# A change to a kernel

A Trainium2 kernel in raw Bass. Each change is traced through the code before it is run; then its result is given, and at the end why.

## The kernel

This version passes the check below. Parts that the changes do not touch are left out, as marked.

~~~python
from contextlib import ExitStack
import concourse.bass as bass
from concourse import mybir
ALU = mybir.AluOpType
ACT = mybir.ActivationFunctionType
AX = mybir.AxisListType
F32 = mybir.dt.float32
F16 = mybir.dt.float16
I32 = mybir.dt.int32
U16 = mybir.dt.uint16
U32 = mybir.dt.uint32
P = 128
WS = 64.0
CS = 1.0 / 16.0
EPS = 1e-5
def layer_kernel(nc, x, w_att, w_bias, w_bo, w_shared, w_expert, out):
    B, L, D = x.shape
    NT = B * L // P
    TB = L // P
    KC = D // P
# ... lines 21 to 23 left out
    FS = w_shared.shape[2] // KC
    NP = FS // (2 * P)
    FE = w_expert.shape[2] // (2 * KC + D // P)
    FC = FE // P
    W1 = KC * 2 * FE
    HALF = P // 2
    NPAIR = E // 2
    NBLK = ((2 * NT * P + E * (HALF - 1)) // HALF + 1) // 2
    NBP = NBLK + 2
    PAIRS = (2 * NT * P // HALF - 3 * E) // 4
    NPB = 2 * PAIRS
    NS = NBLK - NPB
# ... lines 36 to 42 stand in the diff
    NX = 4
    NY = 8
    NA = 3
    AW = w_att.shape[1]
    xrows = nc.dram_tensor("x_rows", (E * CAP + P, RW), U16, kind="Internal").ap()
    xv = x.rearrange("b (t p) d -> b p t d", p=P)
    out_rows = out.rearrange("b l d -> (b l) d")
    outv = out.rearrange("b (t p) d -> b p t d", p=P)
    with ExitStack() as ctx:
# ... lines 52 to 59 left out
        EW = w_expert.shape[2]
# ... lines 61 to 81 left out
        row_f = sb("row_f", [P, 1])
# ... lines 83 to 113 left out
        sg = [sb(f"sg{n}", [P, 512]) for n in range(2)]
        ab = [sb(f"ab{n}", [P, 512]) for n in range(2)]
        ah = [sb(f"ah{n}", [P, 512], F16) for n in range(NP)]
        al = [sb(f"al{n}", [P, 512], F16) for n in range(NP)]
        bT, bK, bV, bQ, bG, bU, bD, bR = (bank(n) for n in ("bT", "bK", "bV", "bQ", "bG", "bU", "bD", "bR"))
# ... lines 119 to 133 left out
        place_at, late, no_rows = sb("place_at", [P, 1]), sb("late", [P, 1]), sb("no_rows", [P, 1])
        half_i, half_f = sb("half_i", [P, NPAIR + 1], I32), sb("half_f", [P, NPAIR + 1])
        upper = sb("upper", [P, 2])
        at_slot = sb("at_slot", [P, 6])
        mix_at, mix_thr, mix_past = (sb(n, [P, NPAIR]) for n in ("mix_at", "mix_thr", "mix_past"))
        slot_w = sb("slot_w", [P, 3, NPAIR + 1])
# ... lines 140 to 148 left out
        bexp_c, past, sign, score, pad_f = (plan[:, n * NBP:(n + 1) * NBP] for n in range(5))
# ... lines 150 to 156 left out
        pad_i = sb("pad_i", [P, NBP], I32)
# ... lines 158 to 167 left out
        dst_row = sb("dst_row", [P, NBP], I32)
# ... lines 169 to 171 left out
        xg = [work[:, 2 + n // 2, n % 2, :].bitcast(F16).rearrange("p (c l) -> p c l", l=P) for n in range(NX)]
        xg_pair = [work[:, 2 + n, :, :].rearrange("p k l -> p (k l)").bitcast(F16).rearrange("p (t c l) -> p c t l", t=2, l=P) for n in range(NX // 2)]
        ar_h, ar_l = ([ws_h[:, m, n * FE:(n + 1) * FE] for n in range(NA)] for m in range(2))
        aT_h, aT_l = ([ws_l[:, m, n * FE:(n + 1) * FE].rearrange("p (c l) -> p c l", l=P) for n in range(NA)] for m in range(2))
        lent = stage[:].bitcast(F16)
        lent_up = lent[:, 0:2 * W1].rearrange("p (s n) -> p s n", s=2)
        lent_down = lent[:, 2 * W1:2 * EW].rearrange("p (c s n) -> p c s n", s=2, n=D)
        ya = [xs[:, n, :] for n in range(NY)]
        cs_row = sg[1][0:1, 0:P]
        names = """x0_in x1_in x2_in x_in att_k_in att_k_hi att_k_lo att_v_in att_v_hi att_v_lo att_in bias_in bo_in up_in gate_in down_in
            ex_in0 ex_in1 ex_in2 att_hi att_lo sh_hi sh_lo ex_hi ex_lo
            const_pool const_dve bias_done out_saved
            first0 first1 ln1_step pln ln2_step mv1_done ve1 ve2 pln2 float_done pow1 pow2 norm1_done norm2_done xn1 xn2 xbo0 xbo1 cs_row t2 h2_turned l2_turned
            t1 h1_done l1_done xT1_in h2_done l2_done xT2_in
            k_ps v_ps q_ps ek_done rk_done eq_done rq_done
            phik_done kv_done kvs_done phiq_done cx_done cxh_done cxl_done wo_ps x1_done
            g_ps u_ps sg_done a_done ah_done al_done d_ps x2_done
# ... lines 189 to 195 stand in the diff
            steps = [(lhs_h, rhs_h), (lhs_l, rhs_h), (lhs_h, rhs_l)]
            for s, (a, b) in enumerate(steps):
                for c in range(n):
                    ins = pe.matmul(dst, a(c), b(c), start=s == 0 and c == 0, stop=s == 2 and c == n - 1)
            return ins
        FOUR = (4, 7)
        def part_of_step(i, k):
            return 3 * (i - 3) + sum(n < i for n in FOUR) + k - (1 if i < B and i not in FOUR else 0)
        def expert_part(p, lo):
            e, j = p // 3, p % 3
            if j < 2:
                half = slice(j * W1 // 2, (j + 1) * W1 // 2)
# ... lines 208 to 210 left out
        def shared_part(m, h, w):
            half = FS // 2
            cols = slice(h * half, (h + 1) * half)
            src = stage_sh[:, m * KC * FS:(m + 1) * KC * FS]
# ... lines 215 to 217 left out
        ON_DVE = 4
# ... lines 219 to 233 left out
        def down_bank(i):
            return bT if i == B - 1 else bD
        def rows_in(b):
            return S[f"xg_in{b % NX}"], sum(32 if n in MIXED else 16 for n in range(b % NX, b + 1, NX))
# ... lines 238 to 244 stand in the diff
            return (b - NS) % 2
        def pair_of(b):
            return (b - NS) // 2
        def result_bank(b):
            return (bV, bQ)[pair_of(b) % 2 if paired(b) else b % 2]
# ... lines 250 to 256 stand in the diff
            return a.rearrange("p (o m) -> p o m", o=1).to_broadcast((P, m, a.shape[1]))
        def wide(a, m):
            return a.rearrange("p (m o) -> p m o", o=1).to_broadcast((P, a.shape[1], m))
        def xs_of(i):
# ... lines 261 to 264 left out
        def _(sp):
# ... lines 266 to 325 left out
            for e in range(E):
                sp.reg_load(end_reg, end_i[0:1, e:e + 1])
                at = sp.snap(end_reg, min_val=e * CAP, max_val=e * CAP + NT * P)
                sp.dma_start(xrows[bass.ds(at, P), :], zero_row).then_inc(S["padded"], 16)
            load_part(23)
            row_reg = sp.alloc_register("row_reg")
# ... lines 332 to 338 stand in the diff
                if b >= NX:
                    sp.wait_ge(S["u_ps"], NP * B + whole_unit(b - NX) + 1)
                at = sp.snap(reg, min_val=0, max_val=E * CAP + P - n)
                sp.dma_start_transpose(xg[b % NX][:, :, t * n:(t + 1) * n], xrows[bass.ds(at, n), 0:2 * D].bitcast(F16)
                                       ).then_inc(got, 16)
            def turn_low(b):
                n = b % NA
# ... lines 346 to 352 stand in the diff
                sp.wait_ge(saved, n)
            sp.wait_ge(S["padded"], 16 * (E + 1))
            for b in range(NX):
                load_rows(b)
# ... lines 357 to 361 left out
            for b in range(NBLK):
                if b < NS:
# ... lines 364 to 369 left out
            sp.wait_ge(S["halves_out"], 16 * NPAIR)
            for q in range(2):
                sp.wait_ge(S[f"scattered{q}"], 16 * ((NBLK + 1 - q) // 2))
        @block.gpsimd
        def _(pool):
            pool.memset(ident[:], 0.0).then_inc(S["const_pool"], 1)
            pool.memset(ones16[:], 1.0).then_inc(S["const_pool"], 1)
            pool.memset(minus_half[:], -0.5).then_inc(S["const_pool"], 1)
            pool.wait_ge(S["const_pool"], 3)
            pool.affine_select(out=ident[:], in_=ident[:], compare_op=ALU.not_equal, fill=1.0, base=0,
                               pattern=[[-1, P]], channel_multiplier=1).then_inc(S["const_pool"], 1)
            pool.affine_select(out=tri[:], in_=ones16[:], compare_op=ALU.is_ge, fill=0.0, base=-1,
                               pattern=[[1, P]], channel_multiplier=-1).then_inc(S["const_pool"], 1)
            pool.affine_select(out=ident16[:], in_=ones16[:], compare_op=ALU.is_equal, fill=0.0, base=0,
                               pattern=[[-1, P]], channel_multiplier=1).then_inc(S["const_pool"], 1)
            pool.iota(iota_i[:], pattern=[[1, NBP]], base=0, channel_multiplier=0).then_inc(S["const_pool"], 1)
# ... lines 386 to 392 stand in the diff
                pool.wait_ge(S["mv1_done"], TB * (i - 1))
                pool.wait_ge(S["xn1"], TB * i)
                pool.tensor_scalar(ve[0][:], mv[0][:, :, 1], EPS, None, ALU.add).then_inc(S["pln"], 1)
                pool.wait_ge(S["pln"], at + 1)
                pool.tensor_tensor(y0[0][:], ve[0][:], minus_half[:], ALU.pow).then_inc(S["pln"], 1)
                pool.wait_ge(S["pln"], at + 2)
                pool.tensor_tensor(nt_[0][:], y0[0][:], y0[0][:], ALU.mult).then_inc(S["pln"], 1)
                pool.wait_ge(S["pln"], at + 3)
                pool.tensor_tensor(nu[0][:], nt_[0][:], ve[0][:], ALU.mult).then_inc(S["pln"], 1)
                pool.wait_ge(S["pln"], at + 4)
                pool.tensor_scalar(nw[:], nu[0][:], 0.5, -1.5, ALU.mult, ALU.add).then_inc(S["pln"], 1)
                pool.wait_ge(S["pln"], at + 5)
                pool.tensor_tensor(neg[:], nw[:], y0[0][:], ALU.mult).then_inc(S["pln"], 1)
                pool.wait_ge(S["pln"], at + 6)
# ... lines 407 to 418 left out
            def norm2(i):
                at = 4 * (i - ON_DVE)
# ... lines 421 to 423 left out
                pool.wait_ge(S["pln2"], at + 1)
                pool.tensor_tensor(nu[1][:], nt_[1][:], ve[1][:], ALU.mult).then_inc(S["pln2"], 1)
                pool.wait_ge(S["pln2"], at + 2)
                pool.tensor_scalar(nw2[:], nu[1][:], 0.5, -1.5, ALU.mult, ALU.add).then_inc(S["pln2"], 1)
                pool.wait_ge(S["pln2"], at + 3)
# ... lines 429 to 433 left out
            def gaps(i):
# ... lines 435 to 437 left out
                pool.tensor_tensor(dlog[:], top[:, :, 0], top[:, :, 1], ALU.subtract).then_inc(S["dlog_done"], 1)
# ... lines 439 to 445 left out
            def token_ids(i):
                if i >= 2:
                    pool.wait_ge(*saved_before(i))
                pool.iota(row_tok[i % 2], pattern=[[P, TB], [1, 1]], base=i * L, channel_multiplier=1).then_inc(S["tok_done"], 1)
# ... lines 450 to 455 left out
            def to_rows(i):
# ... lines 457 to 462 left out
                pool.nop(nofuse=True)
                for t in range(TB):
                    for k in range(2):
                        pool.indirect_dma_start(xrows, bass.IndirectOffsetOnAxis(ap=slot_u[q][:, k, t:t + 1], axis=0),
                                                rows2[q][:, t, :].bitcast(U16), None).then_inc(S[f"saved{q}"], 16)
            n_const = [0]
            def const(ins, wait=False):
                n_const[0] += 1
# ... lines 471 to 490 stand in the diff
                    const(pool.tensor_scalar(place_at[:], at_slot[:, 1:2], row_f[:], at_slot[:, 2:3], ALU.add, ALU.add))
                    const(pool.tensor_scalar(mix_thr[:], mix_thr[:], upper[:, 0:1], None, ALU.add), wait=True)
                elif k == 2:
                    const(pool.memset(sizes[:], 0.0))
                    const(pool.memset(pairs_end[:], 0.0))
                    const(pool.memset(pairs_max[:], float(NPB)))
                    const(pool.memset(hops[:, 0, :], 1.0))
                    const(pool.memset(hops[:, 2, 3 * E - 1:3 * E], 0.0), wait=True)
                    const(pool.memset(hops[:, 0, E - 1:2 * E:E], 1.0 - E))
                    const(pool.memset(hops[:, 0, 3 * E - 1:3 * E], 0.0), wait=True)
                    const(pool.tensor_scalar(base_hop[:], hops[:, 0, :], float(CAP // P), None, ALU.mult), wait=True)
                    const(pool.memset(base_hop[:, 3 * E - 1:3 * E], float(E * CAP)))
                elif k == 3:
# ... lines 504 to 517 stand in the diff
                    const(pool.memset(ends_at[:, 1:2], float(D)))
                    const(pool.tensor_scalar(ends_at[:, 2:3], at_slot[:, 0:1], -HALF * RW / 2.0, D + (P - 1) * RW / 2.0, ALU.mult, ALU.add))
                    const(pool.tensor_scalar(spread_w[:, 0:HALF], ones16[:, 0:HALF], at_slot[:, 3:4], None, ALU.mult))
                    const(pool.tensor_scalar(spread_w[:, HALF:P], ones16[:, HALF:P], at_slot[:, 2:3], None, ALU.subtract))
# ... lines 522 to 530 left out
            pool.wait_ge(S["const_pool"], 11)
            pool.memset(taken[0][:], 0.0).then_inc(S["float_done"], 1)
            pool.tensor_copy(iota_f[:], iota_i[:]).then_inc(S["float_done"], 1)
            pool.tensor_copy(row_f[:], row_i[:]).then_inc(S["float_done"], 1)
            pool.tensor_scalar(base0[:], base_i[:], float(P), None, ALU.mult).then_inc(S["float_done"], 1)
# ... lines 536 to 627 left out
            pool.tensor_tensor(hold_i[:, 1:NBLK], hold_i[:, 1:NBLK], hold0[:, 0:NBLK - 1], ALU.add).then_inc(S["hold_done"], 1)
            hold = {}
            def last_hold():
# ... lines 631 to 635 left out
                then(pool.tensor_scalar(differs, differs, 0.0, -16.0, ALU.is_equal, ALU.mult), wait=False)
                then(pool.tensor_scalar(meets, meets, 0.0, None, ALU.is_le), wait=False)
                then(pool.tensor_scalar(other_way, other_way, 0.0, None, ALU.is_le))
                then(pool.tensor_scalar(differs, differs, 16.0, None, ALU.add), wait=False)
# ... lines 640 to 648 left out
            def scatter(b):
                before = S[f"scattered{(b + 1) % 2}"]
                if b == NBLK - 1:
                    pool.wait_ge(S[f"scattered{b % 2}"], hold[NBLK])
                    pool.nop(nofuse=True)
                elif b >= 2:
                    pool.wait_ge(S[f"scattered{b % 2}"], 16 * (b // 2))
                if held(b):
                    pool.wait_ge(before, hold[b])
                elif b >= 1:
                    pool.wait_ge(before, 16 * ((b + 1) // 2))
                pool.wait_ge(S["dst_done"], b + 1)
                pool.wait_ge(S["y_done"], b + 1)
                if b in MIXED:
                    q = MIXED.index(b)
                    for t in range(2):
                        done = S["halves_out"] if t == 0 else S[f"scattered{b % 2}"]
                        if t == 1:
                            pool.wait_ge(before, 16 * ((b + 1) // 2))
                            pool.wait_ge(S["halves_out"], 16 * (q + 1))
                        pool.nop(nofuse=True)
# ... lines 670 to 680 stand in the diff
                scatter(b)
                if b == NBLK - 9:
                    last_hold()
                if held(b + 1):
# ... lines 685 to 688 left out
        def _(pe):
            def warm(n, dst=bR):
                for _ in range(n):
                    pe.matmul(dst[:, 3 * P:4 * P], ones16[:], ones16[:], start=True, stop=True)
            def turn_first(i):
# ... lines 694 to 696 left out
                for t in range(TB):
                    for k in range(KC):
                        ins = pe.transpose(turn_bank(i)[:, k * L + t * P:k * L + (t + 1) * P],
                                           xn[i % 2][:, t, k * P:(k + 1) * P], ident[:])
                ins.then_inc(S["t1"], 1)
            def project(i, which="kvq"):
# ... lines 703 to 706 left out
                parts = {"k": (0, "k_ps", "rk_done"), "v": (1, "v_ps", "kv_done"), "q": (2, "q_ps", "rq_done")}
                for name in which:
                    m, done, free = parts[name]
                    if i >= 2:
                        pe.wait_ge(S[free], KC * before(i))
# ... lines 712 to 714 left out
                    x1, dst = turned1(i), projected(i, name)
                    if i <= 2 and m == 0:
                        for s, (w, lo) in enumerate(((wh, 0), (wl, 0), (wh, 1))):
# ... lines 718 to 721 left out
                            for c in range(KC):
                                for k in range(KC):
                                    ins = pe.matmul(dst[:, c * L:(c + 1) * L], w[:, k, c * P:(c + 1) * P], x1[:, lo * KC + k, :],
# ... lines 725 to 931 left out
            def spread_plan():
                pe.wait_ge(S["slot_const"], N_CONST)
# ... lines 934 to 945 left out
            down(B - 1, 1)
            down(B - 1, 2)
            def turn_high(b):
# ... lines 949 to 961 stand in the diff
                    pe.wait_ge(*rows_in(b))
                pe.wait_ge(S[free], NP * B + b)
                w = [[we[:, lo, bass.ds(expert(b), 1), :].rearrange("p o (k h n) -> p (o k) h n", k=KC, h=2) for lo in range(2)],
                     [lent_up[:, lo, :].rearrange("p (k h n) -> p k h n", k=KC, h=2) for lo in range(2)]]
                if b in MIXED and half == 0:
                    pe.wait_ge(S["lent"], 6 * MIXED.index(b) + 4)
                x2, n = xg[b % NX], P // two(b)
                for s, (hi, lo) in enumerate(((0, 0), (1, 0), (0, 1))):
                    for k in range(KC):
                        for t in range(two(b)):
                            ins = pe.matmul(dst[t * n:(t + 1) * n, :], x2[:, hi * KC + k, t * n:(t + 1) * n], w[t][lo][:, k, half, :],
                                            start=s == 0 and k == 0, stop=s == 2 and k == KC - 1, skip_group_check=True)
                ins.then_inc(S[done], 1)
            def expert_down(b):
                n = b % NA
                pe.wait_ge(S["ath_done"], b + 1)
                if b == 0:
                    pe.wait_ge(S["ex_lo"], 3 * E)
                w = [wd[:, bass.ds(expert(b), 1), :, :, :].rearrange("p o c s n -> p (o c) s n"), lent_down]
                if b in MIXED:
                    pe.wait_ge(S["lent"], 6 * MIXED.index(b) + 6)
                dst, m = (bV, bQ)[b % 2][:, 0:D], P // two(b)
                if b >= 2:
                    pe.wait_ge(S["y_done"], b - 1)
                for s, (a, lo) in enumerate(((aT_h[n], 0), (aT_h[n], 1), (aT_l[n], 0))):
                    if s == 2:
                        pe.wait_ge(S[f"atl_in{n}"], 16 * (b // NA + 1))
# ... lines 989 to 994 stand in the diff
            def reg_of(b):
                return expert_reg[(NS + pair_of(b)) % 3 if paired(b) else b % 3]
            def load_expert(b):
                pe.reg_load(reg_of(b), blk_expert[b:b + 1, :])
            def pair_up(b, half):
                dst, done, free = ((bG, "g_ps", "sg_done"), (bU, "u_ps", "a_done"))[half]
                f = half_of(b)
                if half == 0 and f == 0:
                    pe.wait_ge(*rows_in(b))
                    pe.wait_ge(*rows_in(b + 1))
                pe.wait_ge(S[free], NP * B + b)
                wh, wl = (we[:, lo, bass.ds(expert(b), 1), :].rearrange("p o (k h n) -> p (o k) h n", k=KC, h=2) for lo in range(2))
                x2 = xg_pair[pair_of(b) % 2]
                for c in range(2):
                    at = (2 * f + c) * P
                    ins = product(pe, dst[:, c * L:(c + 1) * L].rearrange("p (t l) -> p t l", t=2),
                                  lambda k: wh[:, k, half, at:at + P], lambda k: wl[:, k, half, at:at + P],
                                  lambda k: x2[:, k, :, :], lambda k: x2[:, KC + k, :, :], KC)
                ins.then_inc(S[done], 1)
            def pair_down(b):
                n, f, j = b % NA, half_of(b), pair_of(b)
                pe.wait_ge(S["ah_done"], NP * B + b + 1)
                if f == 0:
                    pe.wait_ge(S["y_done"], NS + 2 * (j - 1) if j >= 2 else NS - 1 + j)
                w = wd[:, bass.ds(expert(b), 1), :, :, :].rearrange("p o c s n -> p (o c) s n")
                dst = result_bank(b)
                for s, (a, lo) in enumerate(((ar_h[n], 0), (ar_h[n], 1), (ar_l[n], 0))):
                    if s == 2:
                        pe.wait_ge(S["al_done"], NP * B + b + 1)
                    for c in range(2):
                        for t in range(2):
                            at = c * L + t * P
                            ins = pe.matmul(dst[:, t * D:(t + 1) * D], a[:, at:at + P], w[:, 2 * f + c, lo, :],
                                            start=f + s + t + c == 0, stop=f == 1 and s == 2 and c == 1, skip_group_check=True)
                ins.then_inc(S["o_ps"], 1)
            def expert(b):
                return pe.snap(reg_of(b), min_val=0, max_val=E - 1)
            pe.wait_ge(S["bexp_done"], 1)
            load_expert(0)
# ... lines 1034 to 1043 stand in the diff
                    expert_down(b - 2)
                if b == 1:
                    spread_ends()
                load_expert(b + 1)
            for b in range(NS, NBLK):
                pair_up(b, 0)
# ... lines 1050 to 1057 stand in the diff
                    load_expert(b + 1)
            pair_down(NBLK - 1)
        @block.scalar
        def _(act):
            def exps(i, which="kq"):
                for name, ready, e, r, m, ed, rd, used in (("k", "k_ps", ek, rk, 1, "ek_done", "rk_done", "kvs_done"),
# ... lines 1064 to 1066 left out
                    src = projected(i, name)
# ... lines 1068 to 1074 left out
                    for c in range(KC):
                        act.activation(e[:, c, :], src[:, c * L:(c + 1) * L], ACT.Exp, bias=bias[:, m, c:c + 1],
                                       scale=1.0 / WS).then_inc(S[ed], 1)
                    for c in range(KC):
                        act.activation(r[:, c, :], src[:, c * L:(c + 1) * L], ACT.Identity, bias=bias1[:, m, c:c + 1],
                                       scale=1.0 / WS).then_inc(S[rd], 1)
# ... lines 1081 to 1084 left out
            def context_hi(i):
# ... lines 1086 to 1088 left out
                act.activation(cx_h[:], cx, ACT.Copy).then_inc(S["cxh_done"], 1)
            def normed1(i):
# ... lines 1091 to 1095 left out
                for t in range(TB):
                    act.activation(xn[0][:, t, :], xs[:, TB * i + t, :], ACT.Identity, bias=shift[0][:, t:t + 1],
                                   scale=rstd[0][:, t:t + 1]).then_inc(S["xn1"], 1)
            def row_hi1(i):
# ... lines 1100 to 1102 left out
                act.activation(rows1[:, :, 0, :], xn[0][:], ACT.Copy).then_inc(S["h1_done"], 1)
# ... lines 1104 to 1109 left out
            def turned2_hi():
                act.wait_ge(S["t2"], 1)
                act.activation(xT2[0][:, 0:KC, :].rearrange("p k l -> p (k l)"), bD[:], ACT.Copy).then_inc(S["h2_turned"], 1)
            def normed2(i):
# ... lines 1114 to 1120 left out
                for t in range(TB):
                    act.activation(xn[1][:, t, :], xs[:, TB * i + t, :], ACT.Identity, bias=shift[1][:, t:t + 1],
                                   scale=rstd[1][:, t:t + 1]).then_inc(S["xn2"], 1)
            def row_hi2(i):
                act.wait_ge(S["xn2"], TB * (i + 1))
                if i >= 2:
                    act.wait_ge(*saved_before(i))
                if i >= 3:
# ... lines 1129 to 1138 stand in the diff
                if i >= 1:
                    act.wait_ge(S["d_ps"], n - NP + 1)
                act.activation(ah[f][:], ab[f % 2][:], ACT.Copy).then_inc(S["ah_done"], 1)
            def choice(i):
# ... lines 1143 to 1145 left out
                act.activation(half_gap[:], dlog[:], ACT.Tanh, scale=0.5 / WS).then_inc(S["tanh_done"], 1)
# ... lines 1147 to 1151 left out
                act.activation(row_t[i % 2].rearrange("p t o -> p (t o)"), half_gap[:], ACT.Copy, scale=1.0 / WS).then_inc(S["t_done"], 1)
            def expert_hi(p):
# ... lines 1154 to 1156 left out
                dst, src = expert_part(p, 0)
                act.activation(dst, src, ACT.Copy, scale=WS).then_inc(S["ex_hi"], 1)
            def shared_hi(m, h):
                dst, src = shared_part(m, h, ws_h)
                act.activation(dst, src, ACT.Copy, scale=WS).then_inc(S["sh_hi"], 1)
            def att_hi(cols, src_in, done):
                act.wait_ge(S[src_in], 16)
                act.activation(wa_h[:, cols], stage_att[:, cols], ACT.Copy, scale=WS).then_inc(S[done], 1)
# ... lines 1165 to 1282 left out
            silu(n + 3, 1, bK)
            expert_hi(part_of_step(B, 6))
            act_hi(j, 3)
            def routed_act_hi(b):
                n = b % NA
                act.wait_ge(S["a_done"], NP * B + b + 1)
# ... lines 1289 to 1301 stand in the diff
                if b == 0:
# ... lines 1303 to 1314 stand in the diff
                    at = act.snap(meta_reg, min_val=0, max_val=E * CAP + P - n)
                    act.dma_start(meta[t * n:(t + 1) * n, b, :], xrows[bass.ds(at, n), 2 * D:2 * D + 8]
                                  ).then_inc(S[f"meta_in{b % NX}"], 16)
            for b in range(NBLK):
                silu(NP * B + b, b % 2)
                if 1 <= b <= NS:
                    turned_high(b - 1)
                routed_act_hi(b)
                if 2 <= b <= NS + 1:
                    result(b - 2)
                elif paired(b) and half_of(b) == 0 and b > NS:
# ... lines 1326 to 1332 left out
        def _(dve):
            def stats(n, i, s, at):
                for t in range(TB):
                    dve.bn_stats(st[n][:, t, :], xs[:, TB * i + t, :]).then_inc(S[s], 1)
                dve.wait_ge(S[s], at + 2)
# ... lines 1338 to 1427 left out
            def context_lo(i):
                dve.wait_ge(S["cxh_done"], i - WHOLE + 1)
                dve.tensor_tensor(cx_l[:], cx, cx_h[:], ALU.subtract).then_inc(S["cxl_done"], 1)
            def residual(i):
# ... lines 1432 to 1434 left out
                dve.scalar_tensor_tensor(out=xs_of(i), in0=out_bank(i)[:].rearrange("p (t d) -> p t d", t=TB),
                                         scalar=1.0 / (CS if i < WHOLE else WS * CS),
                                         in1=xs_of(i), op0=ALU.mult, op1=ALU.add).then_inc(S["x1_done"], 1)
# ... lines 1438 to 1446 stand in the diff
                dve.tensor_tensor(al[f][:], ab[f % 2][:], ah[f][:], ALU.subtract).then_inc(S["al_done"], 1)
            def shared_out(i):
                dve.wait_ge(S["d_ps"], NP * (i + 1))
                dve.scalar_tensor_tensor(out=xs_of(i), in0=down_bank(i)[:].rearrange("p (t d) -> p t d", t=TB), scalar=1.0 / WS,
                                         in1=xs_of(i), op0=ALU.mult, op1=ALU.add).then_inc(S["x2_done"], 1)
            def logits(i, k):
                if k == 0:
# ... lines 1454 to 1456 left out
                    dve.nop(nofuse=True)
# ... lines 1458 to 1466 left out
                else:
# ... lines 1468 to 1471 left out
                    dve.tensor_tensor(oh[i % 2][:],
                                      iota_f[:, 0:E].rearrange("p (k t e) -> p k t e", k=1, t=1).to_broadcast((P, 2, TB, E)),
                                      row_e[i % 2][:, :, 0:2].rearrange("p t (k o) -> p k t o", o=1).to_broadcast((P, 2, TB, E)),
                                      ALU.is_equal).then_inc(S["oh_done"], 1)
# ... lines 1476 to 1705 left out
            then(dve.tensor_scalar(taken_pairs, half_f[:], runs_end[:, 2 * E - 1:2 * E], runs_end[:, 3 * E - 1:3 * E], ALU.add, ALU.is_lt),
                 wait=False)
# ... lines 1708 to 1714 left out
            then(dve.tensor_scalar(first_at[:], list_at[:], by_slot[:, 2:3], no_rows[:], ALU.add, ALU.add), wait=False)
# ... lines 1716 to 1718 left out
            then(dve.tensor_scalar(row_at[:], of_slot[:, 1:2], first_at[:], float(E * CAP // P), ALU.add, ALU.min), wait=False)
            dve.tensor_scalar(blk_expert[:], of_slot[:, 0:1], float(E - 1), None, ALU.min).then_inc(S["bexp_done"], 1)
            dve.wait_ge(S["rt"], n_rt[0])
            dve.tensor_scalar(blk_row[:], row_at[:], float(P), None, ALU.mult).then_inc(S["row_done"], 1)
# ... lines 1723 to 1741 left out
            dve.tensor_scalar(past[:, 0:NBLK], bR[:, NBLK:2 * NBLK], row128[:], float(BIG), ALU.is_le, ALU.mult).then_inc(S["spread_out"], 1)
            expert_lo(part_of_step(B, 6))
            shared_out(B - 2)
            def routed_act_lo(b):
                n = b % NA
                dve.wait_ge(S["ah_done"], NP * B + b + 1)
                if b >= NA and paired(b - NA):
# ... lines 1749 to 1755 stand in the diff
                        dve.wait_ge(S["spread_out"], 2)
                        dve.wait_ge(S["pad_done"], 2)
                    dve.wait_ge(*meta_in(b))
                    dve.tensor_scalar(sign[:, b:b + 1], meta_e[:, b, :], bexp_c[:, b:b + 1], -0.5, ALU.is_equal, ALU.add
                                      ).then_inc(S["sign_done"], 1)
                    if b in MIXED:
                        dst, pad, m = half_dst[:, MIXED.index(b), :], half_pad_i[:, MIXED.index(b), :], 2
# ... lines 1763 to 1777 stand in the diff
                if q >= 1 and k == 4:
                    dve.wait_ge(S["o_ps"], MIXED[q - 1] + 1)
                if k == 0:
                    dve.reg_load(lent_reg, blk_expert[HALF + q:HALF + q + 1, :])
                e = dve.snap(lent_reg, min_val=0, max_val=E - 1)
                if k < 4:
                    lo, cols = k // 2, slice(k % 2 * W1 // 2, (k % 2 + 1) * W1 // 2)
                    dst, src = lent_up[:, lo, cols], we[:, lo, bass.ds(e, 1), cols].rearrange("p o n -> p (o n)")
                else:
                    cs = slice((k - 4) * FC // 2, (k - 3) * FC // 2)
                    dst, src = lent_down[:, cs, :, :], wd[:, bass.ds(e, 1), cs, :, :].rearrange("p o c s n -> p (o c) s n")
                dve.tensor_copy(dst, src).then_inc(S["lent"], 1)
            for b in range(NBLK):
                if b >= 1:
                    placed(b, 0)
                swiglu(NP * B + b, b % 2)
# ... lines 1794 to 1799 left out
                if b == 1:
                    dve.wait_ge(S["ends_ps"], 1)
                    dve.tensor_copy(both_toks, bR[:, 0:2 * NBLK].rearrange("p (s b) -> p s b", s=2)).then_inc(S["ends_out"], 1)
                for q in range(NPAIR):
# ... lines 1804 to 1809 stand in the diff
    from concourse.bass_utils import run_bass_kernel_spmd
    a = {k: np.asarray(v) for k, v in inputs.items()}
    def rows(w):
        return w.reshape(-1, P, w.shape[-1]).transpose(1, 0, 2).reshape(P, -1)
    att = [rows(a[f"L0_attn_W{m}"].T) for m in "kvqo"] + [rows(a["L0_ffn_router_w"])]
    w1, w2 = a["L0_ffn_w1"], a["L0_ffn_w2"]
    arrays = {
        "x": a["L0_attn_x"],
        "w_att": np.concatenate(att, axis=1),
        "w_bias": np.stack([a[f"L0_attn_b{m}"].reshape(-1, P).T for m in "qkv"], axis=1),
# ... lines 1820 to 1830 left out
~~~

## The check

Each version is built for the chip and then run in the instruction-level simulator with its race detector on. The run must end, and the outputs must be finite and agree with the reference within bounds. A version can fail by a data race, a semaphore race, a deadlock, NaN or inf, wrong values, a read of memory that it has not written, or a refusal by the build. The simulator fills memory that was never written with NaN and refuses most reads of bytes that still belong to an earlier tile. The race detector takes semaphore waits and drains, with what follows from them, as order. Queue order serves between TensorE's matmuls and transposes, except in the row-tile case below; on another engine it does not order a compute instruction's write after an earlier compute instruction's read, whatever the distance. It also counts as data races, when nothing orders them, two engines on one PSUM bank and 32-partition quadrant, reads included; two matmuls from different row tiles of one tiling mode into one bank and quadrant; and two Pool instructions in which different Q7 cores both read or both write the same 16 partitions, the cores being counted from each operand's start partition. A wait on an engine's compute instruction covers its earlier compute instructions. Most reads of SBUF or PSUM bytes last written under another tensor's name are refused, padding included.

## Change 1, to the kernel above

~~~diff
--- before.py
+++ after.py
@@ -36,7 +36,9 @@
     GAP = 3
     MIX0 = 4
     MIXED = [MIX0 + GAP * q for q in range(NPAIR)]
-    N_CONST = 41
+    LONE = NS - 1
+    HALVED = MIXED + [LONE]
+    N_CONST = 47
     BIG = 2 * NT * P
     CAP = NT * P + P
     RW = 2 * D + 24
@@ -189,7 +191,7 @@
             r_ps top_done topi_done dlog_done oh_done taken_done rank_ps pick_done slot_done
             tok_done tanh_done t_done rows_clear saved0 saved1
             rt pt slot_const spread_in spread_ps spread_out ends_in ends_ps ends_out tok_in0 tok_in1 end_done padded bexp_done pad_done
-            xg_in0 xg_in1 xg_in2 xg_in3 first_meta0 first_meta1 first_meta2 first_meta3 meta_in0 meta_in1 meta_in2 meta_in3 sign_done score_done dst_done ta_ps ath_done atl_in0 atl_in1 atl_in2 o_ps y_done hold_done row_done lent halves_out scattered0 scattered1""".split()
+            xg_in0 xg_in1 xg_in2 xg_in3 first_meta0 first_meta1 first_meta2 first_meta3 meta_in0 meta_in1 meta_in2 meta_in3 sign_done score_done dst_done ta_ps ath_done atl_in0 atl_in1 atl_in2 o_ps y_done hold_done row_done lone_dst lent halves_out scattered0 scattered1""".split()
         S = {n: sem(n) for n in names}
         block = ctx.enter_context(nc.Block(no_gpsimd_drain=True))
         def product(pe, dst, lhs_h, lhs_l, rhs_h, rhs_l, n):
@@ -238,7 +240,7 @@
         def meta_in(b):
             if b < NX:
                 return S[f"first_meta{b}"], 16
-            return S[f"meta_in{b % NX}"], sum(32 if n in MIXED else 16 for n in range(b % NX + NX, b + 1, NX))
+            return S[f"meta_in{b % NX}"], sum(32 if n in HALVED else 16 for n in range(b % NX + NX, b + 1, NX))
         def paired(b):
             return b >= NS
         def half_of(b):
@@ -250,7 +252,9 @@
         def whole_unit(b):
             return b + 1 - half_of(b) if paired(b) else b
         def slot_of(b, t):
-            return b if t == 0 else HALF + MIXED.index(b)
+            return b if t == 0 else HALF + HALVED.index(b)
+        def width(b):
+            return FE // 2 if b == LONE else FE
         def mixed_of(a):
             return a[:, MIX0:MIXED[-1] + 1:GAP]
         def over(a, m):
@@ -332,7 +336,7 @@
             ahead = [(b, 1) for b in MIXED] + [(b, 0) for b in range(NX, NX + 8)]
             ahead_reg = {s: sp.alloc_register(f"row_of{s[0]}_{s[1]}") for s in ahead}
             def load_rows(b, t=0):
-                got, n = S[f"xg_in{b % NX}"], HALF if b in MIXED else P
+                got, n = S[f"xg_in{b % NX}"], HALF if b in HALVED else P
                 slot, reg = slot_of(b, t), ahead_reg[b, t] if (b, t) in ahead else row_reg
                 if (b, t) not in ahead:
                     sp.reg_load(reg, blk_row[slot:slot + 1, :])
@@ -346,7 +350,7 @@
                 sp.wait_ge(S["al_done"], NP * B + b + 1)
                 if b >= NA:
                     sp.wait_ge(S["o_ps"], b - NA + 1)
-                sp.dma_start_transpose(aT_l[n], ar_l[n]).then_inc(S[f"atl_in{n}"], 16)
+                sp.dma_start_transpose(aT_l[n][:, 0:width(b) // P, :], ar_l[n][:, 0:width(b)]).then_inc(S[f"atl_in{n}"], 16)
             sp.wait_ge(S["row_done"], 1)
             for i in (B - 2, B - 1):
                 saved, n = saved_before(i + 2)
@@ -386,7 +390,7 @@
             pool.iota(base_i[:], pattern=[[CAP // P, E]], base=0, channel_multiplier=0).then_inc(S["const_pool"], 1)
             pool.iota(hold0[:], pattern=[[16, NBP // 2], [0, 2]], base=0, channel_multiplier=0).then_inc(S["const_pool"], 1)
             pool.iota(row_i[:], pattern=[[0, 1]], base=0, channel_multiplier=1).then_inc(S["const_pool"], 1)
-            pool.iota(half_i[:], pattern=[[2, NPAIR + 1]], base=-2, channel_multiplier=0).then_inc(S["const_pool"], 1)
+            pool.iota(half_i[:], pattern=[[2, NPAIR + 1]], base=-1, channel_multiplier=0).then_inc(S["const_pool"], 1)
             PLN = 7
             def norm1(i):
                 at = PLN * (i - 2)
@@ -471,20 +475,22 @@
                 ins.then_inc(S["slot_const"], 1)
                 if wait:
                     pool.wait_ge(S["slot_const"], n_const[0])
-            evens, list_pos, here = half_f[:, 1:NPAIR + 1], slot_w[:, 1, 0:1], slot_w[:, 0, 1:NPAIR + 1]
+            odds, list_pos, here, lone = half_f[:, 1:NPAIR + 1], slot_w[:, 1, 0:1], slot_w[:, 0, 1:NPAIR + 1], slot_w[:, 0, 0:1]
             def slot_constants(k):
                 if k == 0:
                     const(pool.tensor_copy(half_f[:], half_i[:]))
                     const(pool.tensor_scalar(upper[:, 0:1], row_f[:], float(HALF), None, ALU.is_ge))
                     const(pool.tensor_scalar(row128[:], row_f[:], 1.0 / P, None, ALU.mult))
-                    const(pool.tensor_scalar(at_slot[:, 2:3], row_f[:], float(HALF + NPAIR), float(P), ALU.is_ge, ALU.mult))
-                    const(pool.memset(slot_w[:, 0, 0:1], 0.0))
+                    const(pool.tensor_scalar(at_slot[:, 2:3], row_f[:], float(HALF + NPAIR + 1), float(P), ALU.is_ge, ALU.mult))
+                    const(pool.tensor_scalar(at_slot[:, 4:5], row_f[:], float(HALF + NPAIR), float(LONE - MIX0 - GAP * NPAIR), ALU.is_ge,
+                                             ALU.mult))
                     const(pool.tensor_scalar(at_slot[:, 0:1], row_f[:], GAP - 1.0, float(MIX0 - GAP * HALF), ALU.mult, ALU.add), wait=True)
                 elif k == 1:
-                    const(pool.tensor_tensor(at_slot[:, 1:2], at_slot[:, 0:1], upper[:, 0:1], ALU.mult))
+                    const(pool.tensor_scalar(at_slot[:, 1:2], at_slot[:, 0:1], upper[:, 0:1], at_slot[:, 4:5], ALU.mult, ALU.add))
+                    const(pool.tensor_copy(pad_i[:, NBLK:NBLK + 1], upper[:, 0:1]))
                     const(pool.tensor_scalar(upper[:, 1:2], upper[:, 0:1], 0.5, None, ALU.mult))
-                    const(pool.tensor_scalar(mix_at[:], evens, GAP / 2.0, float(MIX0), ALU.mult, ALU.add))
-                    const(pool.tensor_scalar(mix_thr[:], evens, (GAP - 3) / -2.0, float(-MIX0 - NPB), ALU.mult, ALU.add))
+                    const(pool.tensor_scalar(mix_at[:], odds, GAP / 2.0, MIX0 - GAP / 2.0, ALU.mult, ALU.add))
+                    const(pool.tensor_scalar(mix_thr[:], odds, (GAP - 3) / -2.0, (GAP - 3) / 2.0 - MIX0 - NPB, ALU.mult, ALU.add))
                     const(pool.tensor_scalar(other[:, 0:1], upper[:, 0:1], float(BIG), None, ALU.mult))
                     const(pool.tensor_scalar(other[:, 1:2], upper[:, 0:1], -float(BIG), float(BIG), ALU.mult, ALU.add))
                     const(pool.tensor_scalar(at_slot[:, 3:4], upper[:, 0:1], -1.0, 1.0, ALU.mult, ALU.add), wait=True)
@@ -504,14 +510,19 @@
                     const(pool.tensor_scalar(here, mix_at[:], place_at[:], None, ALU.is_equal))
                     const(pool.tensor_scalar(late[:], place_at[:], float(NS), -float(NBLK), ALU.is_ge, ALU.mult))
                     const(pool.tensor_scalar(pick_block[:], iota_f[:, 0:NBLK], place_at[:], None, ALU.is_equal))
-                    const(pool.tensor_scalar(slot_w[:, 2, 0:1], upper[:, 1:2], 1.0, None, ALU.mult), wait=True)
+                    const(pool.tensor_scalar(lone, place_at[:], float(LONE), None, ALU.is_equal))
+                    const(pool.tensor_scalar(slot_w[:, 2, 0:1], place_at[:], float(LONE), upper[:, 1:2], ALU.is_lt, ALU.mult), wait=True)
                 else:
                     const(pool.tensor_scalar(list_pos, place_at[:], late[:], float(NPB), ALU.add, ALU.add))
                     const(pool.tensor_tensor(mix_thr[:], mix_thr[:], here, ALU.mult))
                     const(pool.tensor_scalar(slot_w[:, 2, 1:NPAIR + 1], here, upper[:, 1:2], -1.0, ALU.mult, ALU.mult))
                     const(pool.tensor_tensor(at_slot[:, 4:6], here[:, 0:2], here[:, 2:4], ALU.add), wait=True)
                     const(pool.tensor_scalar(mix_past[:], mix_at[:], float(NPB), list_pos, ALU.add, ALU.is_lt))
-                    const(pool.tensor_tensor(at_slot[:, 0:1], at_slot[:, 4:5], at_slot[:, 5:6], ALU.add), wait=True)
+                    const(pool.tensor_scalar(late[:], lone, 3.0, None, ALU.mult))
+                    const(pool.tensor_scalar(at_slot[:, 1:2], lone, -float(LONE + NPB), None, ALU.mult))
+                    const(pool.tensor_scalar(at_slot[:, 0:1], at_slot[:, 4:5], at_slot[:, 5:6], lone, ALU.add, ALU.add), wait=True)
+                    const(pool.tensor_tensor(list_pos, list_pos, at_slot[:, 1:2], ALU.add))
+                    const(pool.tensor_scalar(mix_past[:], mix_past[:], late[:], None, ALU.subtract), wait=True)
                     const(pool.tensor_tensor(slot_w[:, 1, 1:NPAIR + 1], mix_thr[:], mix_past[:], ALU.subtract))
                     const(pool.tensor_tensor(at_slot[:, 2:3], at_slot[:, 0:1], at_slot[:, 3:4], ALU.mult), wait=True)
                     const(pool.tensor_scalar(ends_at[:, 0:1], at_slot[:, 0:1], -0.5, 1.0, ALU.mult, ALU.add))
@@ -670,11 +681,17 @@
                         pool.indirect_dma_start(out_rows, bass.IndirectOffsetOnAxis(ap=half_dst[:, q, t:t + 1], axis=0),
                                                 ya[b % NY], None, bounds_check=NT * P - 1, oob_is_err=False,
                                                 compute_op=ALU.add).then_inc(done, 16)
+                elif b == LONE:
+                    pool.nop(nofuse=True)
+                    pool.indirect_dma_start(half_rows, bass.IndirectOffsetOnAxis(ap=dst_row[:, NBLK:NBLK + 1], axis=0),
+                                            ya[b % NY][:, 0:D // 2], None, bounds_check=2 * NT * P - 1, oob_is_err=False,
+                                            compute_op=ALU.add).then_inc(S[f"scattered{b % 2}"], 16)
                 else:
                     pool.nop(nofuse=True)
                     pool.indirect_dma_start(out_rows, bass.IndirectOffsetOnAxis(ap=dst_row[:, b:b + 1], axis=0),
                                             ya[b % NY], None, bounds_check=NT * P - 1, oob_is_err=False,
                                             compute_op=ALU.add).then_inc(S[f"scattered{b % 2}"], 16)
+            half_rows = out_rows.rearrange("n (h d) -> (n h) d", h=2)
             pool.wait_ge(S["out_saved"], 16 * B)
             pool.wait_ge(S["hold_done"], 1)
             for b in range(NBLK):
@@ -949,13 +966,13 @@
                 pe.wait_ge(S["ah_done"], NP * B + b + 1)
                 if b >= 1:
                     pe.wait_ge(S["ath_done"], b)
-                for c in range(FC):
+                for c in range(width(b) // P):
                     ins = pe.matmul(bK[:, c * P:(c + 1) * P], ar_h[b % NA][:, c * P:(c + 1) * P], ident16[:], start=True, stop=True)
                 ins.then_inc(S["ta_ps"], 1)
             def two(b):
                 return 2 if b in MIXED else 1
             def turned_late(b):
-                return b in MIXED or b in (1, 2)
+                return b in HALVED or b in (1, 2)
             def expert_up(b, half):
                 dst, done, free = ((bG, "g_ps", "sg_done"), (bU, "u_ps", "a_done"))[half]
                 if half == 0:
@@ -989,6 +1006,35 @@
                     for c in range(FC):
                         for t in range(two(b)):
                             ins = pe.matmul(dst[t * m:(t + 1) * m, :], a[:, c, t * m:(t + 1) * m], w[t][:, c, lo, :],
+                                            start=s == 0 and c == 0, stop=s == 2 and c == FC - 1, skip_group_check=True)
+                ins.then_inc(S["o_ps"], 1)
+            def lone_up(half):
+                dst, done, free = ((bG, "g_ps", "sg_done"), (bU, "u_ps", "a_done"))[half]
+                if half == 0:
+                    pe.wait_ge(*rows_in(LONE))
+                    pe.wait_ge(S["lent"], 6 * NPAIR + 4)
+                pe.wait_ge(S[free], NP * B + LONE)
+                x2, n = xg[LONE % NX], FE // 2
+                for s, (hi, lo) in enumerate(((0, 0), (1, 0), (0, 1))):
+                    w = lent_up[:, lo, :].rearrange("p (k h n) -> p k h n", k=KC, h=2)
+                    for k in range(KC):
+                        for t in range(2):
+                            ins = pe.matmul(dst[t * HALF:(t + 1) * HALF, 0:n], x2[:, hi * KC + k, 0:HALF], w[:, k, half, t * n:(t + 1) * n],
+                                            start=s == 0 and k == 0, stop=s == 2 and k == KC - 1, skip_group_check=True)
+                ins.then_inc(S[done], 1)
+            def lone_down():
+                n, m = LONE % NA, D // 2
+                pe.wait_ge(S["ath_done"], LONE + 1)
+                pe.wait_ge(S["lent"], 6 * NPAIR + 6)
+                pe.wait_ge(S["y_done"], LONE - 1)
+                dst = result_bank(LONE)
+                for s, (a, lo) in enumerate(((aT_h[n], 0), (aT_h[n], 1), (aT_l[n], 0))):
+                    if s == 2:
+                        pe.wait_ge(S[f"atl_in{n}"], 16 * (LONE // NA + 1))
+                    for c in range(FC):
+                        at = c // 2 * HALF
+                        for t in range(2):
+                            ins = pe.matmul(dst[t * HALF:(t + 1) * HALF, 0:m], a[:, c % 2, at:at + HALF], lent_down[:, c, lo, t * m:(t + 1) * m],
                                             start=s == 0 and c == 0, stop=s == 2 and c == FC - 1, skip_group_check=True)
                 ins.then_inc(S["o_ps"], 1)
             expert_reg = [pe.alloc_register(f"expert_reg{q}") for q in range(3)]
@@ -1034,10 +1080,14 @@
             down(B - 1, 3)
             pe.wait_ge(S["ex_lo"], 3 * E - 1)
             for b in range(NS):
-                expert_up(b, 0)
-                if b >= 1 and not turned_late(b):
-                    turn_high(b - 1)
-                expert_up(b, 1)
+                if b == LONE:
+                    lone_up(0)
+                    lone_up(1)
+                else:
+                    expert_up(b, 0)
+                    if b >= 1 and not turned_late(b):
+                        turn_high(b - 1)
+                    expert_up(b, 1)
                 if turned_late(b):
                     turn_high(b - 1)
                 if b >= 2:
@@ -1050,8 +1100,10 @@
                 if b == NS:
                     turn_high(NS - 1)
                 pair_up(b, 1)
-                if b <= NS + 1:
+                if b == NS:
                     expert_down(b - 2)
+                elif b == NS + 1:
+                    lone_down()
                 if b > NS:
                     pair_down(b - 1)
                 if half_of(b) == 1 and b < NBLK - 1:
@@ -1129,10 +1181,11 @@
                     act.wait_ge(S["xT2_in"], 16 * TB * (i - 2))
                 act.activation(rows2[i % 2][:, :, 0:D], xn[1][:], ACT.Copy).then_inc(S["h2_done"], 1)
             def silu(n, q, src=bG):
+                m = width(n - NP * B)
                 act.wait_ge(S["g_ps"], n + 1)
                 if n >= 2:
                     act.wait_ge(S["a_done"], n - 1)
-                act.activation(sg[q][:], src[:], ACT.Silu, scale=1.0 / WS).then_inc(S["sg_done"], 1)
+                act.activation(sg[q][:, 0:m], src[:, 0:m], ACT.Silu, scale=1.0 / WS).then_inc(S["sg_done"], 1)
             def act_hi(i, f):
                 n = NP * i + f
                 act.wait_ge(S["a_done"], n + 1)
@@ -1289,13 +1342,14 @@
                 if b >= NA:
                     act.wait_ge(S["al_done"], NP * B + b - NA + 1)
                     act.wait_ge(S["o_ps" if paired(b - NA) else "ta_ps"], b - NA + 1)
-                act.activation(ar_h[n], ab[b % 2][:], ACT.Copy).then_inc(S["ah_done"], 1)
+                act.activation(ar_h[n][:, 0:width(b)], ab[b % 2][:, 0:width(b)], ACT.Copy).then_inc(S["ah_done"], 1)
             def turned_high(b):
                 n = b % NA
                 act.wait_ge(S["ta_ps"], b + 1)
                 if b >= NA:
                     act.wait_ge(S["o_ps"], b - NA + 1)
-                act.activation(aT_h[n].rearrange("p c l -> p (c l)"), bK[:], ACT.Copy).then_inc(S["ath_done"], 1)
+                m = width(b)
+                act.activation(aT_h[n].rearrange("p c l -> p (c l)")[:, 0:m], bK[:, 0:m], ACT.Copy).then_inc(S["ath_done"], 1)
             def result(b):
                 act.wait_ge(S["o_ps"], whole_unit(b) + 1)
                 act.wait_ge(S["score_done"], b + 1)
@@ -1303,12 +1357,12 @@
                     act.wait_ge(S["out_saved"], 16 * B)
                 if b >= NY:
                     act.wait_ge(S[f"scattered{b % 2}"], 16 * ((b - NY) // 2 + 1))
-                t = half_of(b) if paired(b) else 0
-                act.activation(ya[b % NY], result_bank(b)[:, t * D:(t + 1) * D], ACT.Copy, scale=score[:, b:b + 1]
+                t, m = half_of(b) if paired(b) else 0, D // 2 if b == LONE else D
+                act.activation(ya[b % NY][:, 0:m], result_bank(b)[:, t * D:t * D + m], ACT.Copy, scale=score[:, b:b + 1]
                                ).then_inc(S["y_done"], 1)
             meta_reg = act.alloc_register("meta_reg")
             def load_meta(b):
-                parts = 2 if b in MIXED else 1
+                parts = 2 if b in HALVED else 1
                 for t in range(parts):
                     n, slot = P // parts, slot_of(b, t)
                     act.reg_load(meta_reg, blk_row[slot:slot + 1, :])
@@ -1438,9 +1492,10 @@
                 dve.wait_ge(S["x1_done"], i + 1)
                 dve.nop(nofuse=True)
             def swiglu(n, q, src=bU):
+                m = width(n - NP * B)
                 dve.wait_ge(S["sg_done"], n + 1)
                 dve.wait_ge(S["u_ps"], n + 1)
-                dve.scalar_tensor_tensor(out=ab[q][:], in0=src[:], scalar=1.0 / WS, in1=sg[q][:], op0=ALU.mult,
+                dve.scalar_tensor_tensor(out=ab[q][:, 0:m], in0=src[:, 0:m], scalar=1.0 / WS, in1=sg[q][:, 0:m], op0=ALU.mult,
                                          op1=ALU.mult).then_inc(S["a_done"], 1)
             def act_lo(i, f):
                 dve.wait_ge(S["ah_done"], NP * i + f + 1)
@@ -1749,7 +1804,8 @@
                     dve.wait_ge(S["o_ps"], b - NA + 1)
                 elif b >= NA:
                     dve.wait_ge(S[f"atl_in{n}"], 16 * (b // NA))
-                dve.tensor_tensor(ar_l[n], ab[b % 2][:], ar_h[n], ALU.subtract).then_inc(S["al_done"], 1)
+                m = width(b)
+                dve.tensor_tensor(ar_l[n][:, 0:m], ab[b % 2][:, 0:m], ar_h[n][:, 0:m], ALU.subtract).then_inc(S["al_done"], 1)
             def placed(b, k):
                 if k == 0:
                     if b == 0:
@@ -1763,15 +1819,20 @@
                     else:
                         dst, pad, m = dst_row[:, b:b + 1], pad_i[:, b:b + 1], 1
                     dve.scalar_tensor_tensor(out=dst, in0=meta_tok[:, b, :].to_broadcast((P, m)), scalar=2 * BIG - 1,
-                                             in1=pad, op0=ALU.bitwise_and, op1=ALU.bitwise_or).then_inc(S["dst_done"], 1)
+                                             in1=pad, op0=ALU.bitwise_and, op1=ALU.bitwise_or
+                                             ).then_inc(S["lone_dst" if b == LONE else "dst_done"], 1)
                 else:
+                    if b == LONE:
+                        dve.wait_ge(S["lone_dst"], 1)
+                        dve.scalar_tensor_tensor(out=dst_row[:, NBLK:NBLK + 1], in0=dst_row[:, b:b + 1], scalar=1,
+                                                 in1=pad_i[:, NBLK:NBLK + 1], op0=ALU.logical_shift_left, op1=ALU.bitwise_or
+                                                 ).then_inc(S["dst_done"], 1)
                     dve.wait_ge(S["sign_done"], b + 1)
                     dve.tensor_scalar(score[:, b:b + 1], meta_t[:, b, :], sign[:, b:b + 1], 0.5 / WS, ALU.mult, ALU.add
                                       ).then_inc(S["score_done"], 1)
             shared_out(B - 1)
             lent_reg = dve.alloc_register("lent_reg")
             def lend_weights(q, k):
-                b = MIXED[q]
                 if q == 0 and k == 0:
                     dve.wait_ge(S["bexp_done"], 1)
                     dve.wait_ge(S["ex_hi"], 3 * E)
@@ -1804,6 +1865,12 @@
                     if MIXED[q] - 3 <= b < MIXED[q]:
                         for k in ((0, 1), (2, 3), (4, 5))[b - MIXED[q] + 3]:
                             lend_weights(q, k)
+                if b == MIXED[-1]:
+                    for k in range(4):
+                        lend_weights(NPAIR, k)
+                if b == LONE:
+                    for k in range(4, 6):
+                        lend_weights(NPAIR, k)
 def kernel(**inputs):
     import numpy as np
     import concourse.bacc as bacc
~~~

### Trace

Step 1. The hunks in order.
- Constants: `LONE = NS - 1`, `HALVED`, `N_CONST` 41 to 47.
- One more semaphore, `lone_dst`.
- `meta_in` counts 32 for LONE. `slot_of` gives it a second slot, HALF + NPAIR. `width` halves FE for it.
- SP: LONE loads 64 rows and transposes a narrower `ar_l`.
- Pool: `half_i` base is -1. Constants in `slot_w`, `at_slot`, `mix_past`, `late` and `pad_i` column NBLK change. The scatter of LONE goes to `half_rows`.
- PE: `turn_high` narrows; `lone_up`, `lone_down` and their places in the loops are new.
- Act: `silu`, `routed_act_hi`, `turned_high` and `result` narrow; meta loads twice.
- DVE: `swiglu` and `routed_act_lo` narrow; `placed` writes `dst_row` column NBLK; `lend_weights` runs once more.

Step 2. The constant count. k==0 loses the memset and gains `at_slot[:, 4:5]`: 0. k==1 gains the `pad_i` copy: 1. k==3 gains `lone`: 1. The last branch gains `late`, `at_slot[:, 1:2]`, `list_pos` and `mix_past`: 4. The sum is 41 + 6 = 47, so `wait_ge(S["slot_const"], N_CONST)` is met exactly at the end.

Step 3. Representative shapes. `here[:, 0:2]` plus `here[:, 2:4]` means NPAIR = 4, E = 8. FE = 512 follows from the 512-wide `ab`, and FC = 4. The `x.shape` values are not printed; taking NT = 16 as a working size: NBLK = 36, NPB = 20, NS = 16, LONE = 15, MIXED = 4, 7, 10, 13.

Step 4. Do Pool constants race with each other? `at_slot[:, 4:5]` is written in k==0, whose last line waits; k==1 reads it as a scalar. `late` is read by `list_pos`, then the `at_slot[:, 4:6]` line waits, then `late` is rewritten. `mix_past` reads the old `list_pos` in one group; the new `list_pos` is written after that group's wait. The in-place `mix_past` subtraction waits before `slot_w[:, 1, 1:]` reads it. All operands start at partition 0, so each core stays on its own partitions.

Step 5. Are the slot numbers right? Slot 64: 2·64 - 188 = -60, place 4. Slot 68: -52 plus (15 - 4 - 12) = -53, place 15. Slot 69 gets +128 and leaves the range. Odds 1, 3, 5, 7 give `mix_at` 4, 7, 10, 13; `mix_thr` stays -24.
For LONE the list position is 35 - 35 = 0. `mix_past` there is 1 - 3 = -2, so each taken pair adds 2: position 2·taken, the last half when the number of halves is odd. The column-0 indicator becomes 1, like a mixed slot's.
A pair is now taken if 2q + 1 is below the number of halves, which leaves exactly that odd half. At most (4096 + 504)//64 = 71 halves exist, so at most 35 whole or mixed blocks plus one half are needed.
When the number is even, LONE points past the half list; `base_hop[:, 3E-1]` is E·CAP and `row_at`, which counts in units of P rows, is clipped at `E * CAP // P`. The selection at lines 1708 to 1714 is left out.

Step 6. `lone_up`. LONE receives one transposed load of 64 columns, and `rows_in` counts 16 for it, since MIXED still governs that. Only `x2[..., 0:HALF]` is read, so the other 64 columns do not matter. `dst[t * HALF:...]` puts t = 0 in quadrants 0-1 and t = 1 in 2-3. The Trainium skill's PSUM page says `first_mm` clears only the written quadrants of a bank, so the two interleaved groups do not clear each other. Columns 0:256 are written, and `silu` and `swiglu` read only `0:m`. For shared units `n - NP * B` is negative, so their width stays FE.

Step 7. Turn and `lone_down`. Partition t·64 + r, column c·128 + p holds hidden index t·256 + c·128 + p. The down loop uses `a[:, c % 2, at:at + HALF]` with at = c//2·64 against `lent_down[:, c]`: chunk c agrees. Two chunks of `aT_h` and `aT_l` are written and only two read. `atl_in0` after blocks 0, 3, ..., 15 is 96, equal to 16·(15//3 + 1).

Step 8. Can `lone_down` clobber a bank? LONE is odd, so bQ, last read by `result(13)`. The wait is y_done 14, which covers it. `pair_down(16)` uses bV and waits y_done 15; the next pair uses bQ and waits y_done 16, so LONE has been evacuated.

Step 9. The lent buffers. At DVE b = 13, k = 0..3 overwrite `lent_up`. The preceding `swiglu` waited `u_ps` for block 13, after both `expert_up` halves. At b = 15, k = 4 waits `o_ps` >= MIXED[3] + 1 = 14, after `expert_down(13)`. The `lent` total is 24 + 4, then 24 + 6, matching `lone_up` and `lone_down`. `lent_reg` is loaded at k = 0 and nothing reloads it before k = 4. The removed `b = MIXED[q]` would have failed for q = 4; no printed line of the function uses b.

Step 10. Does that wait deadlock? `expert_down(13)` follows `lone_up` and `turn_high(14)` on PE. Of the lending, `lone_up` needs only `lent` 28, lent at b = 13, and `swiglu(15)` needs only `lone_up` and silu. Act reaches `turned_high(14)` once `turn_high(14)` has run. No link needs the later lending. `lone_down` at b = 17 follows `pair_up(17, 1)`, which needs `a_done` of block 16, on DVE after the lending. The chain moves.

Step 11. Destination. Both partition halves of meta for LONE come from the same 64 rows, through slots 15 and 68; `meta_in` counts 32 + 16 + 32 for blocks 7, 11 and 15. `dst_row` column 15 is the token or BIG pad; the shift by 1 and OR with `pad_i[:, NBLK]` (0 below partition 64, 1 above) picks the half row. BIG shifted exceeds `2 * NT * P - 1`, so pads drop; a real token stays inside. Shift and OR are raw-bit operations on int32. `lone_dst` is waited before the read, and `dst_done` moves to the second write. `ya[:, 0:D//2]` is exactly what `result` wrote. The increment of `scattered1` stays 16.

Step 12. Are `pad_i` column NBLK and the write-after-pad order sound? `pad_i` is NBP = NBLK + 2 wide. The DVE waits `pad_done` 2 before placing block 0. The writer of the other columns is left out; whether it spans column NBLK is unseen. Likewise the order of `placed(b, 1)` before `placed(b + 1, 0)` lies in left-out lines.

Step 13. Hold ordering. `ends_at` now uses `at_slot[:, 0]`, which includes `lone`, so the last row becomes row 63 of LONE. `spread_w` also splits slots 15 and 68 by partition half. `spread_ends` and `held` are left out; with lower-slot weights for partitions below 64, the range stays that of slot 15.

Step 14. Weighing. No printed line leads to a fault. The riskiest new access is the overwrite of `lent_down` by the added lending, closed by `dve.wait_ge(S["o_ps"], MIXED[q - 1] + 1)`; next is the narrow scatter, which rests partly on unseen hold code. The forecast is a pass, with residual risk in the hold plan and `pad_i`.

Verdict before the run: it passes the check (chance of passing: 77 in 100).

### Result

The version passed the check. It also gave the right result on a Trainium2 chip.

## Why change 1 passed

A near version deadlocked:

~~~text
DeadlockException: Deadlock detected!
simulate(): machine quiescent with 41 timeline(s) still parked — deadlock:
  core 0 I-10470: parked on SemWait { wait: SyncWait { sync_type: semaphore, id: 177, ant_name: Some("a_done"), wait_mode: sem_ge_imm, wait_value: Some(29), wait_reg: None }, receive_overhead_ns: 4 }
  core 0 I-1180: parked on SemWait { wait: SyncWait { sync_type: semaphore, id: 235, ant_name: Some("row_done"), wait_mode: sem_ge_imm, wait_value: Some(1), wait_reg: None }, receive_overhead_ns: 8 }
[cut]
~~~

From that version to this one:

~~~diff
--- before.py
+++ after.py
@@ -39,5 +39,5 @@
     LONE = NS - 1
     HALVED = MIXED + [LONE]
-    N_CONST = 48
+    N_CONST = 47
     BIG = 2 * NT * P
     CAP = NT * P + P
~~~

The easiest thing to break was the count of Pool constants. Each `const(...)` gives one `ins.then_inc(S["slot_const"], 1)`, and PE's `spread_plan` opens with `pe.wait_ge(S["slot_const"], N_CONST)`, which has to equal the number of calls. The change removes the `slot_w[:, 0, 0:1]` memset and adds `at_slot[:, 4:5]` (net 0), then adds the `pad_i` copy (1), `lone` (1), and `late`, `at_slot[:, 1:2]`, `list_pos` and `mix_past` (4). 41 + 6 = 47 matches `N_CONST = 47`.

The near version differs only in `N_CONST = 48`, so the 48th increment never comes and DVE stays in its own wait for that count. The printed message names later waiters: `row_done` at 1 (Pool's wait) and `a_done` at 29. Both are downstream: `blk_row`, which raises `row_done`, and the `swiglu` that would raise `a_done` to 29 come after that wait on DVE. DVE's own `slot_const` wait is not in the printed part. The rule is from the code and the message: a wait above the total of increments is never met. The other new accesses whose order is printed are closed by their waits, for example `lent_down` by `dve.wait_ge(S["o_ps"], MIXED[q - 1] + 1)`.

The trace in hindsight. Step 2 decided it: 0 + 1 + 1 + 4 added to 41 gives 47, and the near run shows that one more stops the kernel. Steps 8 to 10 close the bank and lending order with printed waits: `y_done` 14, 15 and 16, `lent` 28 and 30, `o_ps` 14. Step 3's NT = 16 is an assumed size. Steps 5, 12 and 13 rested on left-out lines: the last half's selection, the writer of the other `pad_i` columns, and the `held` plan. The simulator run settles that these gave no fault under the check; the separate chip run gave the right result.

To carry over. When a change adds or removes increments that a single wait counts by a constant, recount every branch that increments and compare the total with that constant.
